# A change to a kernel

A Trainium2 kernel in raw Bass. Each change is traced through the code before it is run; then its result is given, and at the end why.

## The inputs

From the reference program:

~~~python
kernel_name = 'mk_perceiver_d4_seqx_r4_d57b8e'
~~~

The reference program's inputs, by name, type and shape:

~~~text
x: float32 [1, 128, 256]
ctx_1024: float32 [1, 12544, 256]
fside_SxS2_0: float32 [128, 12544]
fside_BxS2_0: float32 [1, 12544]
mask_BxS2_ik0: int32 [1, 12544]
mask_Bx1x1xS2_fk0: float32 [1, 1, 1, 12544]
L0_xattn_q_w: float32 [256, 256]
L0_xattn_q_b: float32 [256]
L0_xattn_k_w: float32 [256, 256]
L0_xattn_k_b: float32 [256]
L0_xattn_v_w: float32 [256, 256]
L0_xattn_v_b: float32 [256]
L0_attn_Wq: float32 [256, 256]
L0_attn_bq: float32 [256]
L0_attn_Wk: float32 [256, 256]
L0_attn_bk: float32 [256]
L0_attn_Wv: float32 [256, 256]
L0_attn_bv: float32 [256]
L0_ffn_Wg: float32 [256, 16]
L0_ffn_bg: float32 [16]
L0_ffn_w1: float32 [16, 256, 256]
L0_ffn_b1: float32 [16, 1]
L0_ffn_w2: float32 [16, 256, 256]
L0_ffn_b2: float32 [16, 1]
L0_ffn_w3: float32 [16, 256, 256]
L0_ffn_b3: float32 [16, 1]
L1_xattn_Wk: float32 [256, 256]
L1_xattn_bk: float32 [256]
L1_xattn_Wv: float32 [256, 256]
L1_xattn_bv: float32 [256]
L1_xattn_Wq: float32 [256, 256]
L1_xattn_bq: float32 [256]
L1_xattn_Wo: float32 [256, 256]
L1_xattn_bo: float32 [256]
L1_attn_Wq: float32 [256, 256]
L1_attn_Wk: float32 [256, 256]
L1_attn_Wv: float32 [256, 256]
L1_attn_Wb: float32 [256, 4]
L1_attn_conv_q_w: float32 [256, 4]
L1_attn_conv_k_w: float32 [256, 4]
L1_attn_conv_v_w: float32 [256, 4]
L1_attn_ms_w3: float32 [256, 3]
L1_attn_ms_w15: float32 [256, 15]
L1_attn_ms_w31: float32 [256, 31]
L1_attn_kernel_mix_w: float32 [192, 64]
L1_attn_channel_mixer_w: float32 [256, 256]
L1_attn_fusion_w1: float32 [268, 512]
L1_attn_fusion_b1: float32 [512]
L1_attn_fusion_w2: float32 [512, 12]
L1_attn_fusion_b2: float32 [12]
L1_attn_o_norm_w: float32 [64]
L1_attn_Wo: float32 [256, 256]
L1_ffn_gate_w: float32 [256, 8]
L1_ffn_w1: float32 [8, 256, 512]
L1_ffn_b1: float32 [8, 512]
L1_ffn_ln1_g: float32 [8, 512]
L1_ffn_ln1_b: float32 [8, 512]
L1_ffn_w2: float32 [8, 512, 256]
L1_ffn_b2: float32 [8, 256]
L1_ffn_ln_g: float32 [256]
L1_ffn_ln_b: float32 [256]
L2_xattn_wq: float32 [256, 256]
L2_xattn_bq: float32 [256]
L2_xattn_wk: float32 [256, 256]
L2_xattn_bk: float32 [256]
L2_xattn_wv: float32 [256, 256]
L2_xattn_bv: float32 [256]
L2_xattn_wo: float32 [256, 256]
L2_xattn_bo: float32 [256]
L2_attn_W: float32 [256, 768]
L2_ffn_w1: float32 [256, 1024]
L2_ffn_b1: float32 [1024]
L2_ffn_w2: float32 [1024, 256]
L2_ffn_b2: float32 [256]
L3_xattn_Wq: float32 [256, 256]
L3_xattn_bq: float32 [256]
L3_xattn_Wk: float32 [256, 256]
L3_xattn_bk: float32 [256]
L3_xattn_Wv: float32 [256, 256]
L3_xattn_bv: float32 [256]
L3_xattn_Wo: float32 [256, 256]
L3_xattn_bo: float32 [256]
L3_attn_ln_w: float32 [256]
L3_attn_ln_b: float32 [256]
L3_attn_w_qkv: float32 [768, 256]
L3_attn_w_out: float32 [256, 256]
L3_ffn_centroids: float32 [8, 256]
L3_ffn_ln_g: float32 [8, 256]
L3_ffn_ln_b: float32 [8, 256]
L3_ffn_w1: float32 [8, 1024, 256]
L3_ffn_b1: float32 [8, 1024]
L3_ffn_w2: float32 [8, 256, 1024]
L3_ffn_b2: float32 [8, 256]
~~~

## The kernel

This version passes the check below. Parts that the changes do not touch are left out, as marked.

~~~python
from contextlib import ExitStack
import numpy as np
import concourse.bass as bass
from concourse import mybir
F32 = mybir.dt.float32
I32 = mybir.dt.int32
F32R = mybir.dt.float32r
ALU = mybir.AluOpType
ACT = mybir.ActivationFunctionType
AX = mybir.AxisListType.X
P = 128
D = 256
DC = D // P
NKEYS = 12544
HX = 16
HD = D // HX
# ... lines 17 to 21 left out
    def sb(self, name, shape, dtype=F32):
        return self.stack.enter_context(self.nc.sbuf_tensor(f"{self.name}_{name}", shape, dtype))
    def ps(self, name, shape=(P, 512), dtype=F32):
        return self.stack.enter_context(self.nc.psum_tensor(f"{self.name}_{name}", list(shape), dtype))
    def sem(self, name):
        if name not in self.sems:
            self.sems[name] = self.nc.alloc_semaphore(f"{self.name}_{name}")
        return self.sems[name]
# ... lines 30 to 33 left out
KB = 512
NBLK = NKEYS // KB
# ... lines 36 to 40 left out
TURN_LAG = 4
COPY_LAG = 3
# ... lines 43 to 46 left out
ALPHA_STEP, OT_COPY_STEP, OUT_STEP, ADD_STEP = 0, 6, 8, 7
# ... lines 48 to 50 left out
def cross_attention(nc, st, name, w, mask_kind):
    m = Module(nc, name)
    sb, ps, sem = m.sb, m.ps, m.sem
    x, ident = st["x"], st["ident"]
# ... lines 55 to 59 left out
    xnT = sb("xnT", [P, DC, P])
    wq, wk, wv = (sb(n, [P, DC, D]) for n in ("wq", "wk", "wv"))
    wo = sb("wo", [P, DC, D]) if has_wo else None
# ... lines 63 to 67 left out
    SLOTS = 3
# ... lines 69 to 76 left out
    kT = sb("kT", [P, 2, 2, DC, KB], F32R)
# ... lines 78 to 80 left out
    mask = sb("mask", [P, 2, KB]) if mask_kind else None
# ... lines 82 to 98 left out
    LAST = NBLK
# ... lines 100 to 178 left out
                e.dma_start(wo[:], w["wo"].rearrange("(c p) n -> p c n", p=P)).then_inc(sem("out_weights"), 16)
# ... lines 180 to 325 left out
            e.wait_ge(sem("q_weights"), 32)
# ... lines 327 to 350 left out
            e.activation(rstd[:, 0:1], rstd[:, 1:2], ACT.Sqrt).then_inc(sem("root"), 1)
# ... lines 352 to 392 left out
            e.wait_ge(sem("k_weights"), 16)
# ... lines 394 to 398 left out
            e.wait_ge(sem("v_weights"), 16)
# ... lines 400 to 416 left out
            e.wait_ge(sem("root"), 1)
# ... lines 418 to 431 left out
            e.wait_ge(sem("k_weights"), 16)
# ... lines 433 to 437 left out
            e.wait_ge(sem("v_weights"), 16)
            low(wv[:], wv_part, "v_weights_high", "v_weights_split")
            k_low(0, 0, 1)
            e.wait_ge(sem("q_weights"), 32)
# ... lines 442 to 533 left out
SLOTS = 8
WAVES = 16
LAG = 7
RING = 3
GROUP = 64
MROWS = 112
TOP, MASK = 3 * HD, 3 * HD + 2
# ... lines 541 to 544 left out
    sb, ps, sem = m.sb, m.ps, m.sem
    x, ident = st["x"], st["ident"]
# ... lines 547 to 552 left out
    xnT = sb("xnT", [P, DC, P])
# ... lines 554 to 556 left out
    wo = sb("wo", [P, DC, D]) if has_wo else None
# ... lines 558 to 562 left out
    nat = sb("nat", [P, SLOTS, P])
    q_max = sb("q_max", [P, SLOTS, P], F32R)
    q_sub = sb("q_sub", [P, SLOTS, P], F32R)
    kT = sb("kT", [P, 2, 2, DC, KB2], F32R)
# ... lines 567 to 570 left out
    mask = sb("mask", [MROWS, MROWS]) if mask_kind else None
# ... lines 572 to 637 left out
                e.dma_start(raw[:], w["mask"].rearrange("o (a n) -> (o a) n", a=MROWS)).then_inc(sem("mask_loaded"), 16)
# ... lines 639 to 642 left out
                        allow_slow_non_contiguous=True).then_inc(sem("q_weights"), 16)
# ... lines 644 to 660 left out
                e.dma_start(wo[:], w["wo"].rearrange("(c p) n -> p c n", p=P)).then_inc(sem("out_weights"), 16)
# ... lines 662 to 812 left out
            e.wait_ge(sem("q_weights"), 32)
# ... lines 814 to 831 left out
            mm.then_inc(sem("q_turned"), 1)
# ... lines 833 to 901 left out
            e.activation(rstd[:, 0:1], rstd[:, 1:2], ACT.Sqrt).then_inc(sem("root"), 1)
            e.wait_ge(sem("k_weights"), 16)
# ... lines 904 to 906 left out
            e.wait_ge(sem("v_weights"), 16)
# ... lines 908 to 941 left out
            e.wait_ge(sem("root"), 1)
# ... lines 943 to 964 left out
            e.wait_ge(sem("q_turned"), 1)
# ... lines 966 to 1038 left out
def chain(e, sem):
    count = [0]
    def link(i):
        count[0] += 1
        i.then_inc(sem, 1)
        e.wait_ge(sem, count[0])
    return link
def norm_scratch(m, tag):
    return m.sb(f"{tag}_stats", [P, 6]), m.sb(f"{tag}_mean_var", [P, 2]), m.sb(f"{tag}_rstd", [P, 2])
def norm_vector(e, m, link, tag, scratch, src, out, eps=1e-5):
# ... lines 1049 to 1059 left out
def turn_chunks(e, ident, bank, src, chunks=DC):
    for c in range(chunks):
        i = e.transpose(bank[:, c * P:(c + 1) * P], src[:, c * P:(c + 1) * P], ident[:])
    return i
def project_turned(e, bank, w, xT, chunks_out=DC, at=0):
    for oc in range(chunks_out):
        for c in range(DC):
            i = e.matmul(bank[:, at + oc * P:at + (oc + 1) * P], w[:, c, oc * P:(oc + 1) * P], xT[:, c, :],
                         start=c == 0, stop=c == DC - 1)
    return i
def project_rows(e, out, xT, w, chunks=DC):
    for c in range(chunks):
        i = e.matmul(out, xT[:, c, :], w[:, c, :], start=c == 0, stop=c == chunks - 1)
    return i
def chunked(w):
    return w.rearrange("(c p) n -> p c n", p=P)
def one_head_attention(nc, st, name, w, kind):
    m = Module(nc, name)
    sb, ps, sem = m.sb, m.ps, m.sem
    x, ident = st["x"], st["ident"]
# ... lines 1080 to 1082 left out
    xn, xnT = sb("xn", [P, D]), sb("xnT", [P, DC, P])
    wq, wk, wv = (sb(n, [P, DC, D]) for n in ("wq", "wk", "wv"))
    bq, bk, bv = (sb("bq", [P, DC]), sb("bk", [P, DC]), sb("bv", [P, D])) if columns else (None, None, None)
    mask = sb("mask", [P, P])
    qT, kT, v = sb("qT", [P, DC, P]), sb("kT", [P, DC, P]), sb("v", [P, D])
# ... lines 1088 to 1091 left out
    loads = [(wq, chunked(w["wq"])), (wk, chunked(w["wk"])), (wv, chunked(w["wv"])), (mask, w["mask"])]
# ... lines 1093 to 1098 left out
                e.dma_start(t[:], src).then_inc(sem("weights"), 16)
# ... lines 1100 to 1104 left out
            e.wait_ge(sem("weights"), 16 * len(loads))
# ... lines 1106 to 1128 left out
            e.wait_ge(sem("weights"), 16 * len(loads))
# ... lines 1130 to 1146 left out
            e.wait_ge(sem("weights"), 16 * len(loads))
# ... lines 1148 to 1176 left out
def token_choice_experts(nc, st, name, w):
    m = Module(nc, name)
    sb, ps, sem = m.sb, m.ps, m.sem
    x, ident = st["x"], st["ident"]
    E, K, RING = 16, 64, 8
    scratch = norm_scratch(m, "ln")
    xn, xnT = sb("xn", [P, D]), sb("xnT", [P, DC, P])
    wg, bg = sb("wg", [P, DC, E]), sb("bg", [E, 1])
    b12, b3 = sb("b12", [P, 2, E]), sb("b3", [E, 1])
# ... lines 1186 to 1193 left out
    with nc.Block() as block:
# ... lines 1195 to 1241 left out
        def _(e):
# ... lines 1243 to 1245 left out
            for x_ in range(E):
# ... lines 1247 to 1250 left out
                e.activation(h1[:, x_ % 2].rearrange("p c n -> p (c n)"), p_h1[x_ % 2][:, 0:D], ACT.Relu,
                             bias=b12[:, 0, x_:x_ + 1]).then_inc(sem("h1_done"), 1)
# ... lines 1253 to 1255 left out
                e.activation(h2[:, x_ % 2].rearrange("p c n -> p (c n)"), p_h2[x_ % 2][:, 0:D], ACT.Relu,
                             bias=b12[:, 1, x_:x_ + 1]).then_inc(sem("h2_done"), 1)
        @block.vector
        def _(e):
# ... lines 1260 to 1271 left out
            for k in range(K // 8):
                src = prob if k == 0 else left
# ... lines 1274 to 1287 left out
def top_two_experts(nc, st, name, w):
    m = Module(nc, name)
    sb, ps, sem = m.sb, m.ps, m.sem
    x, ident = st["x"], st["ident"]
    E, H = 8, 512
    HC = H // P
    scratch, scratch2 = norm_scratch(m, "ln"), norm_scratch(m, "out")
    xn, xnT = sb("xn", [P, D]), sb("xnT", [P, DC, P])
# ... lines 1296 to 1313 left out
    with nc.Block() as block:
# ... lines 1315 to 1332 left out
        def _(e):
# ... lines 1334 to 1339 left out
            for x_ in range(E):
# ... lines 1341 to 1344 left out
                for c in range(DC):
                    i = e.matmul(p_h[x_ % 2][:], xnT[:, c, :], w1[:, x_, c, :], start=False, stop=c == DC - 1)
# ... lines 1347 to 1351 left out
            def second(x_):
                e.wait_ge(sem("activated"), x_ + 1)
# ... lines 1354 to 1356 left out
                project_rows(e, p_y[x_ % 2][:, 0:D], a[:, x_ % 2], w2[:, x_], HC).then_inc(sem("y_made"), 1)
            for x_ in range(E):
                e.wait_ge(sem("h_normed"), x_ + 1)
                if x_ >= 2:
                    e.wait_ge(sem("activated"), x_ - 1)
                turn_chunks(e, ident, p_t[x_ % 2], h[:, x_], HC).then_inc(sem("h_turned"), 1)
# ... lines 1363 to 1366 left out
        def _(e):
            norm_scalar(e, m, "ln", scratch)
            e.wait_ge(sem("low"), 1)
            e.activation(gates[:, 0:E], logits[:], ACT.Exp, bias=low[:, 0:1], accum_out=total[:]).then_inc(sem("exped"), 1)
            for x_ in range(E):
                e.wait_ge(sem("h_made"), x_ + 1)
                e.copy(h[:, x_], p_h[x_ % 2][:]).then_inc(sem("h_copied"), 1)
            e.wait_ge(sem("h_vars"), 1)
            e.activation(rstd[:, 0, :], rstd[:, 1, :], ACT.Sqrt).then_inc(sem("h_roots"), 1)
            e.wait_ge(sem("small_weights"), 112)
            for x_ in range(E):
# ... lines 1378 to 1380 left out
                for c in range(HC):
                    i = e.activation(a[:, x_ % 2, c, :], p_t[x_ % 2][:, c * P:(c + 1) * P], ACT.Gelu,
                                     bias=b1n[:, x_, c:c + 1], scale=g1[:, x_, c:c + 1])
                i.then_inc(sem("activated"), 1)
            norm_scalar(e, m, "out", scratch2)
        @block.vector
        def _(e):
            link = chain(e, sem("vector_chain"))
            norm_vector(e, m, link, "ln", scratch, x[:], xn[:])
            e.wait_ge(sem("xn_turned"), 1)
            e.tensor_copy(xnT[:].rearrange("p c n -> p (c n)"), p_x[:, 0:D]).then_inc(sem("xnT_copied"), 1)
            e.wait_ge(sem("gated"), 1)
            link(e.tensor_copy(logits[:], p_g[:, 0:E]))
            link(e.tensor_reduce(low[:], logits[:], AX, ALU.max))
            e.tensor_scalar(low[:], low[:], -1.0, None, ALU.mult).then_inc(sem("low"), 1)
            e.wait_ge(sem("exped"), 1)
            link(e.reciprocal(inv[:], total[:]))
# ... lines 1398 to 1404 left out
            link(e.reciprocal(inv[:], total[:]))
# ... lines 1406 to 1419 left out
            link(e.reciprocal(rstd[:, 1, :], rstd[:, 0, :]))
            for x_ in range(E):
                e.tensor_scalar(h[:, x_], h[:, x_], mean_var[:, x_, 0:1], rstd[:, 1, x_:x_ + 1],
                                ALU.subtract, ALU.mult).then_inc(sem("h_normed"), 1)
            for x_ in range(E):
                e.wait_ge(sem("y_made"), x_ + 1)
                if x_:
                    e.wait_ge(sem("y_added"), x_)
                e.scalar_tensor_tensor(acc[:], p_y[x_ % 2][:, 0:D], weight[:, x_:x_ + 1], acc[:],
                                       ALU.mult, ALU.add).then_inc(sem("y_added"), 1)
            e.wait_ge(sem("y_added"), E)
            norm_vector(e, m, link, "out", scratch2, acc[:], y[:])
            e.wait_ge(sem("out_normed"), 1)
            e.wait_ge(sem("small_weights"), 112)
            link(e.tensor_tensor(y[:], y[:], out_g[:], ALU.mult))
            link(e.tensor_tensor(y[:], y[:], out_b[:], ALU.add))
            e.tensor_tensor(x[:], x[:], y[:], ALU.add)
# ... lines 1437 to 1457 stand in the diff
    fb1 = sb("fb1", [P, HC])
    fw2, fb2 = sb("fw2", [P, HC, G]), sb("fb2", [P, G])
    onorm, wo = sb("onorm", [P, HW]), sb("wo", [P, DC, D])
    below = sb("below", [P, LEVELS, P])
# ... lines 1462 to 1472 stand in the diff
    AT, BT = sb("AT", [P, NH, P]), sb("BT", [P, 2, NH, P])
    X, XT, Y = sb("X", [P, NH, P]), sb("XT", [P, NH, P]), sb("Y", [P, NH, P])
    locT = sb("locT", [P, NH, P])
    u = sb("u", [P, NH, HW])
    mixedT = sb("mixedT", [P, DC, P])
    branch = sb("branch", [P, 3, NH, HW])
    absmean = sb("absmean", [P, 3, NH])
    absT = sb("absT", [G, P])
    hid = sb("hid", [P, HC, P])
    lg, mx, den, inv = sb("lg", [P, NH, 3]), sb("mx", [P, NH]), sb("den", [P, NH]), sb("inv", [P, NH])
# ... lines 1483 to 1576 stand in the diff
            project_rows(e, bank[2][:, 0:D], oT, wo).then_inc(sem("out_made"), 1)
# ... lines 1578 to 1606 stand in the diff
            e.activation(oinv[:, 0, :], oinv[:, 1, :], ACT.Sqrt).then_inc(sem("o_roots"), 1)
        @block.vector
        def _(e):
            link = chain(e, sem("vector_chain"))
# ... lines 1611 to 1674 stand in the diff
                        src, tap, dst = vpad[:, c, at:at + P], taps[s][:, c, j:j + 1], ms[:, s, c, :]
# ... lines 1676 to 1711 stand in the diff
            e.tensor_tensor(lg[:], lg[:], mx[:].unsqueeze(2).broadcast_to([P, NH, 3]), ALU.subtract).then_inc(sem("lg_shifted"), 1)
            e.wait_ge(sem("wts_exp"), 1)
            link(e.tensor_reduce(den[:], wts[:], AX, ALU.add))
            link(e.reciprocal(inv[:], den[:]))
            link(e.tensor_tensor(wts[:], wts[:], inv[:].unsqueeze(2).broadcast_to([P, NH, 3]), ALU.mult))
            for j in range(3):
                ww = wts[:, :, j:j + 1].broadcast_to([P, NH, HW])
                if j == 0:
                    link(e.tensor_tensor(o[:], branch[:, j], ww, ALU.mult))
                else:
                    link(e.tensor_tensor(part[:], branch[:, j], ww, ALU.mult))
                    link(e.tensor_tensor(o[:], o[:], part[:], ALU.add))
            link(e.tensor_tensor(part[:], o[:], o[:], ALU.mult))
            link(e.tensor_reduce(oss[:], part[:], AX, ALU.add))
            e.tensor_scalar(oinv[:, 1, :], oss[:], 1.0 / HW, 1e-5, ALU.mult, ALU.add).then_inc(sem("o_squares"), 1)
            e.wait_ge(sem("o_roots"), 1)
            link(e.reciprocal(oinv[:, 1, :], oinv[:, 0, :]))
            link(e.tensor_tensor(o[:], o[:], oinv[:, 1, :].unsqueeze(2).broadcast_to([P, NH, HW]), ALU.mult))
            e.tensor_tensor(o[:], o[:], onorm[:].unsqueeze(1).broadcast_to([P, NH, HW]), ALU.mult).then_inc(sem("o_done"), 1)
            e.wait_ge(sem("o_turned"), 1)
            e.tensor_copy(flat(oT), bank[1][:, 0:D]).then_inc(sem("oT_copied"), 1)
# ... lines 1733 to 1735 left out
STEP = 256.0
MAGIC = 1.5 * 2.0 ** 23
def rounded_ffn(nc, st, name, w):
    m = Module(nc, name)
    sb, ps, sem = m.sb, m.ps, m.sem
    x, ident = st["x"], st["ident"]
    F = 1024
    FC, H = F // P, F // 2
    scratch = norm_scratch(m, "ln")
    xn, xnT = sb("xn", [P, D]), sb("xnT", [P, DC, P])
# ... lines 1746 to 1748 left out
    quarter, warm = sb("quarter", [P, 1]), sb("warm", [P, 1])
# ... lines 1750 to 1756 left out
    with nc.Block() as block:
        @block.sync
        def _(e):
            for half in range(2):
                e.dma_start(w1[:, :, half * H:(half + 1) * H],
                            chunked(w["w1"])[:, :, half * H:(half + 1) * H]).then_inc(sem(f"w1_loaded_{half}"), 16)
            e.dma_start(b1[:], w["b1"].rearrange("o (c p) -> (o p) c", p=P),
                        allow_slow_non_contiguous=True).then_inc(sem("b1_loaded"), 16)
            e.dma_start(w2[:], chunked(w["w2"])).then_inc(sem("w2_loaded"), 16)
            e.dma_start(b2[:], w["b2"]).then_inc(sem("w2_loaded"), 16)
        @block.gpsimd
        def _(e):
            e.memset(quarter[:], 0.25).then_inc(sem("quarter"), 1)
# ... lines 1770 to 1773 left out
        def _(e):
            e.wait_ge(sem("ln_normed"), 1)
            turn_chunks(e, ident, p_x, xn).then_inc(sem("xn_turned"), 1)
            e.wait_ge(sem("xnT_copied"), 1)
            for pair in range(4):
                if pair % 2 == 0:
                    e.wait_ge(sem(f"w1_loaded_{pair // 2}"), 16)
                for n in range(2):
                    f = slice((2 * pair + n) * P, (2 * pair + n + 1) * P)
                    for k in range(DC):
                        i = e.matmul(p_h[pair][:, n * P:(n + 1) * P], w1[:, k, f], xnT[:, k, :], start=k == 0, stop=k == DC - 1)
# ... lines 1785 to 1793 left out
        def _(e):
            norm_scalar(e, m, "ln", scratch)
            e.wait_ge(sem("quarter"), 1)
            e.activation(warm[:], quarter[:], ACT.Gelu).then_inc(sem("warmed"), 1)
            e.wait_ge(sem("b1_scaled"), 1)
            def evacuate(pair):
                e.wait_ge(sem("h_made"), pair + 1)
                for n in range(2):
                    fc = 2 * pair + n
                    e.activation(h[:, fc // 4, fc % 4 * P:(fc % 4 + 1) * P], p_h[pair][:, n * P:(n + 1) * P], ACT.Identity,
                                 bias=b1_steps[:, fc:fc + 1], scale=STEP).then_inc(sem("h_out"), 1)
# ... lines 1805 to 1844 left out
def window_attention(nc, st, name, w):
    m = Module(nc, name)
    sb, ps, sem = m.sb, m.ps, m.sem
    x, ident = st["x"], st["ident"]
    NH, HW = 4, 64
# ... lines 1850 to 1852 left out
    wqkv, wo = sb("wqkv", [P, DC, 3 * D]), sb("wo", [P, DC, D])
    cos, sin = sb("cos", [P, HW]), sb("sin", [P, HW])
    mask = sb("mask", [P, P])
    qk = sb("qk", [P, 2 * NH, HW])
# ... lines 1857 to 1865 left out
    loads = ((ln_w, w["ln_w"]), (ln_b, w["ln_b"]), (wqkv, chunked(w["wqkv"])), (wo, chunked(w["wo"])),
             (cos, w["cos"]), (sin, w["sin"]), (mask, w["mask"]))
    with nc.Block() as block:
# ... lines 1869 to 1871 left out
                e.dma_start(t[:], src).then_inc(sem("weights"), 16)
# ... lines 1873 to 1911 left out
        def _(e):
# ... lines 1913 to 1917 left out
            e.wait_ge(sem("weights"), 16 * len(loads))
# ... lines 1919 to 1924 left out
            over = lambda t, a, b: t[:, a:b].unsqueeze(1).broadcast_to([P, 2 * NH, b - a])
            H = HW // 2
# ... lines 1927 to 1951 left out
def nearest_expert(nc, st, name, w):
    m = Module(nc, name)
    sb, ps, sem = m.sb, m.ps, m.sem
    x, ident = st["x"], st["ident"]
    E, F, RING = 8, 1024, 4
    FC = F // P
    scratch, scratch2 = norm_scratch(m, "ln"), norm_scratch(m, "ln2")
    xn, xnT, xh, xhT = sb("xn", [P, D]), sb("xnT", [P, DC, P]), sb("xh", [P, D]), sb("xhT", [P, DC, P])
# ... lines 1960 to 2096 left out
            e.dma_start(st["ident"][:], a["c_ident"]).then_inc(m.sem("loaded"), 16)
# ... lines 2098 to 2129 left out
        w.update(mixer=a["L1_attn_channel_mixer_w"], fw1=a["L1_attn_fusion_w1"], fb1=a["L1_attn_fusion_b1"],
                 fw2=a["L1_attn_fusion_w2"], fb2=a["L1_attn_fusion_b2"], onorm=a["L1_attn_o_norm_w"],
                 below=a["c_below"], causalT=a["c_upper"])
# ... lines 2133 to 2199 left out
    mix = a["L1_attn_kernel_mix_w"].reshape(3, 64, 64).transpose(1, 0, 2)
# ... lines 2201 to 2232 left out
~~~

## The check

Each version is built for the chip and then run in the instruction-level simulator with its race detector on. The run must end, and the outputs must be finite and agree with the reference within bounds. A version can fail by a data race, a semaphore race, a deadlock, NaN or inf, wrong values, a read of memory that it has not written, or a refusal by the build. The simulator fills memory that was never written with NaN and refuses most reads of bytes that still belong to an earlier tile.

## Change 1, to the kernel above

~~~diff
--- before.py
+++ after.py
@@ -1437,21 +1437,25 @@
     m.end()
 TAPS = (3, 15, 31)
 LEAD = max(TAPS) - 1
+DIAG_AT = (0, 16, 31, 47, 62)
 def delta_rule_attention(nc, st, name, w):
     m = Module(nc, name)
     sb, ps, sem = m.sb, m.ps, m.sem
     x, ident = st["x"], st["ident"]
     NH, HW = 4, 64
     LEVELS = 7
+    LAST = LEVELS - 1
     H2 = 2 * D
     HC = H2 // P
     G = 3 * NH
+    Q, K, V = 0, 1, 2
     scratch = norm_scratch(m, "ln")
     xn, xnT = sb("xn", [P, D]), sb("xnT", [P, DC, P])
     wqkv = sb("wqkv", [P, 3, DC, D])
     wb = sb("wb", [P, DC, NH])
     short = sb("short", [P, 3, DC, 4])
     taps = [sb(f"taps{n}", [P, DC, n]) for n in TAPS]
+    diag = sb("diag", [P, DC, TAPS[2], P])
     mix = sb("mix", [P, 2, 3, HW])
     mixer = sb("mixer", [P, DC, D])
     fw1, fw1b = sb("fw1", [P, DC, H2]), sb("fw1b", [G, H2])
@@ -1462,11 +1466,12 @@
     causalT = sb("causalT", [P, P])
     pre = sb("pre", [P, 3, DC, 3 + P])
     conv = sb("conv", [P, 3, DC, P])
+    tapped = sb("tapped", [P, DC, P])
     act = sb("act", [P, 3, DC, P])
     vpad = sb("vpad", [P, DC, LEAD + P])
     ms = sb("ms", [P, 3, DC, P])
-    nat = sb("nat", [P, 3, NH, HW])
-    sq, ss, root, scl = sb("sq", [P, 2, NH, HW]), sb("ss", [P, 2 * NH]), sb("root", [P, 2 * NH]), sb("scl", [P, 2 * NH])
+    nat = sb("nat", [P, 2, NH, HW])
+    sq, ss, root, scl = sb("sq", [P, NH, HW]), sb("ss", [P, 2, NH]), sb("root", [P, 2, NH]), sb("scl", [P, 2, NH])
     beta = sb("beta", [P, NH])
     kb, vb = sb("kb", [P, NH, HW]), sb("vb", [P, NH, HW])
     qT, kT, kbT = sb("qT", [P, DC, P]), sb("kT", [P, DC, P]), sb("kbT", [P, DC, P])
@@ -1483,94 +1488,194 @@
     wts = sb("wts", [P, NH, 3])
     o, part, oss, oinv = sb("o", [P, NH, HW]), sb("part", [P, NH, HW]), sb("oss", [P, NH]), sb("oinv", [P, 2, NH])
     oT = sb("oT", [P, DC, P])
+    nothing = sb("nothing", [1, 2 * D])
     bank = [ps(f"bank{i}") for i in range(8)]
     flat = lambda t: t[:].rearrange("p a b -> p (a b)")
-    loads = [(wqkv[:, i], chunked(w[n])) for i, n in enumerate(("Wq", "Wk", "Wv"))]
-    loads += [(wb[:], chunked(w["Wb"])), (short[:], w["short"])]
-    first_loads = len(loads)
-    loads += [(t[:], w[f"ms{n}"]) for t, n in zip(taps, TAPS)]
-    loads += [(mix[:], w["mix"]), (mixer[:], chunked(w["mixer"])), (fw1[:], chunked(w["fw1"][0:D, :])),
-              (fw1b[:], w["fw1"][D:D + G, :]), (fb1[:], w["fb1"]), (fw2[:], chunked(w["fw2"])), (fb2[:], w["fb2"]),
-              (onorm[:], w["onorm"]), (wo[:], chunked(w["Wo"])), (below[:], w["below"]), (causalT[:], w["causalT"])]
-    FIRST, ALL = 16 * first_loads, 16 * (len(loads) - first_loads)
+    loop_loads = [(below[:], w["below"]), (taps[0][:], w["ms3"]), (taps[1][:], w["ms15"]),
+                  (fw1[:], chunked(w["fw1"][0:D, :])), (causalT[:], w["causalT"])]
+    last_loads = [(mix[:], w["mix"]), (mixer[:], chunked(w["mixer"])),
+                  (fw1b[:], w["fw1"][D:D + G, :]), (fb1[:], w["fb1"]), (fw2[:], chunked(w["fw2"])), (fb2[:], w["fb2"]),
+                  (onorm[:], w["onorm"]), (wo[:], chunked(w["Wo"]))]
+    LOOP, ALL = 16 * len(loop_loads), 16 * len(last_loads)
     def half(h):
         return slice(HW * (h % 2), HW * (h % 2) + HW), h // 2
     with nc.Block() as block:
         @block.sync
         def _(e):
-            for n, (t, src) in enumerate(loads):
-                e.dma_start(t, src).then_inc(sem("first_weights" if n < first_loads else "weights"), 16)
+            e.dma_start(wqkv[:, K], chunked(w["Wk"])).then_inc(sem("k_weights"), 16)
+            e.dma_start(short[:], w["short"]).then_inc(sem("short_loaded"), 16)
+            e.dma_start(taps[2][:], w["ms31"]).then_inc(sem("taps_loaded"), 16)
+            e.dma_start(wb[:], chunked(w["Wb"])).then_inc(sem("beta_weights"), 16)
+            for t, src in loop_loads:
+                e.dma_start(t, src).then_inc(sem("loop_weights"), 16)
+            for t, src in last_loads:
+                e.dma_start(t, src).then_inc(sem("weights"), 16)
         @block.gpsimd
         def _(e):
+            link = chain(e, sem("pool_chain"))
+            e.memset(nothing[:], 0.0).then_inc(sem("pads"), 1)
             e.memset(pre[:, :, :, 0:3], 0.0).then_inc(sem("pads"), 1)
             e.memset(vpad[:, :, 0:LEAD], 0.0).then_inc(sem("pads"), 1)
+            def spread_taps(g):
+                first, last = DIAG_AT[g], DIAG_AT[g + 1]
+                c, at = divmod(first, TAPS[2])
+                n = last - first
+                e.tensor_tensor(diag[:, c, at:at + n, :], ident[:].unsqueeze(1).broadcast_to([P, n, P]),
+                                taps[2][:, c, at:at + n].unsqueeze(2).broadcast_to([P, n, P]),
+                                ALU.mult).then_inc(sem("diag_made"), 1)
+            e.wait_ge(sem("taps_loaded"), 16)
+            spread_taps(0)
+            e.wait_ge(sem("short_loaded"), 16)
+            e.wait_ge(sem("pre_copied"), 3)
+            for j in range(4):
+                src = pre[:, Q, :, j:j + P]
+                over = short[:, Q, :, j:j + 1].broadcast_to([P, DC, P])
+                if j == 0:
+                    link(e.tensor_tensor(conv[:, Q], src, over, ALU.mult))
+                else:
+                    link(e.tensor_tensor(tapped[:], src, over, ALU.mult))
+                    link(e.tensor_tensor(conv[:, Q], conv[:, Q], tapped[:], ALU.add))
+            e.nop().then_inc(sem("q_convolved"), 1)
+            for g in range(1, 4):
+                spread_taps(g)
         @block.tensor
         def _(e):
+            def spread(first, last):
+                for k in range(first, last):
+                    if k in DIAG_AT:
+                        e.wait_ge(sem("diag_made"), DIAG_AT.index(k) + 1)
+                    c, j = divmod(k, TAPS[2])
+                    t = e.matmul(bank[5][:, c * P:(c + 1) * P], diag[:, c, j, :], vpad[:, c, j:j + P],
+                                 start=j == 0, stop=j == TAPS[2] - 1)
+                return t
+            e.wait_ge(sem("pads"), 3)
             e.wait_ge(sem("ln_normed"), 1)
             turn_chunks(e, ident, bank[0], xn).then_inc(sem("xn_turned"), 1)
             e.wait_ge(sem("xnT_copied"), 1)
-            e.wait_ge(sem("first_weights"), FIRST)
-            for i in range(3):
-                project_turned(e, bank[1 + i], wqkv[:, i], xnT).then_inc(sem("qkv_made"), 1)
+            e.wait_ge(sem("k_weights"), 16)
+            project_turned(e, bank[2], wqkv[:, K], xnT).then_inc(sem("qkv_made"), 1)
+            e.wait_ge(sem("v_weights"), 16)
+            project_turned(e, bank[3], wqkv[:, V], xnT).then_inc(sem("qkv_made"), 1)
+            e.wait_ge(sem("q_weights"), 16)
+            project_turned(e, bank[1], wqkv[:, Q], xnT).then_inc(sem("qkv_made"), 1)
+            e.wait_ge(sem("beta_weights"), 16)
             project_rows(e, bank[0][:, 0:NH], xnT, wb).then_inc(sem("beta_made"), 1)
-            for i in range(3):
-                e.wait_ge(sem("activated"), i + 1)
-                for c in range(DC):
-                    t = e.transpose(bank[4 + i // 2][:, (i % 2) * D + c * P:(i % 2) * D + (c + 1) * P],
-                                    act[:, i, c, :], ident[:])
-                t.then_inc(sem("qkv_turned"), 1)
-            for n, (src, b) in enumerate(((nat[:, 1], 1), (kb[:], 2), (nat[:, 0], 3))):
-                e.wait_ge(sem("rows_ready"), n + 1)
-                turn_chunks(e, ident, bank[b], src.rearrange("p a b -> p (a b)")).then_inc(sem("rows_turned"), 1)
-            e.wait_ge(sem("turned_copied"), 3)
+            e.wait_ge(sem("k_activated"), 1)
+            for c in range(DC):
+                t = e.transpose(bank[4][:, c * P:(c + 1) * P], act[:, K, c, :], ident[:])
+            t.then_inc(sem("k_turned"), 1)
+            e.wait_ge(sem("v_activated"), 1)
+            for c in range(DC):
+                t = e.transpose(bank[5][:, c * P:(c + 1) * P], act[:, V, c, :], ident[:])
+            t.then_inc(sem("v_turned"), 1)
+            e.wait_ge(sem("pre_copied"), 3)
+            e.wait_ge(sem("k_rows"), 1)
+            turn_chunks(e, ident, bank[1], nat[:, K].rearrange("p a b -> p (a b)")).then_inc(sem("k_rows_turned"), 1)
+            e.wait_ge(sem("kb_rows"), 1)
+            turn_chunks(e, ident, bank[2], flat(kb)).then_inc(sem("kb_rows_turned"), 1)
+            e.wait_ge(sem("kT_copied"), 1)
+            e.wait_ge(sem("kbT_copied"), 1)
+            for h in range(NH):
+                r, c = half(h)
+                t = e.matmul(bank[2 + h % 2][:, (h // 2) * P:(h // 2 + 1) * P], kT[r, c, :], kbT[r, c, :],
+                             start=True, stop=True)
+            t.then_inc(sem("A_made"), 1)
+            e.wait_ge(sem("vpad_made"), 1)
             e.wait_ge(sem("branch_copied"), 1)
-            for out, a, b in ((2, kT, kbT), (6, kT, qT)):
-                for h in range(NH):
-                    r, c = half(h)
-                    t = e.matmul(bank[out + h % 2][:, (h // 2) * P:(h // 2 + 1) * P], a[r, c, :], b[r, c, :],
-                                 start=True, stop=True)
-                t.then_inc(sem("products"), 1)
-            for level in range(LEVELS):
-                e.wait_ge(sem("B_masked"), level + 1)
+            spread(0, 6)
+            e.wait_ge(sem("first_XT"), 1)
+            for h in range(NH):
+                t = e.transpose(bank[1][:, h * P:(h + 1) * P], XT[:, h, :], ident[:])
+            t.then_inc(sem("first_X_turned"), 1)
+            spread(6, 10)
+            for level in range(1, LEVELS):
+                if level == 1:
+                    e.wait_ge(sem("first_B_masked"), 1)
+                    e.wait_ge(sem("first_X_copied"), 1)
+                else:
+                    e.wait_ge(sem("X_updated"), level - 1)
                 for h in range(NH):
                     t = e.matmul(bank[4][:, h * P:(h + 1) * P], BT[:, level % 2, h, :], X[:, h, :], start=True, stop=True)
                 t.then_inc(sem("BX_made"), 1)
-                e.wait_ge(sem("BX_copied"), level + 1)
-                for h in range(NH):
-                    t = e.matmul(bank[1][:, h * P:(h + 1) * P], XT[:, h, :], Y[:, h, :], start=True, stop=True)
-                t.then_inc(sem("XBX_made"), 1)
+                if level == 1:
+                    spread(10, 16)
+                elif level == 2:
+                    e.wait_ge(sem("q_activated"), 1)
+                    for c in range(DC):
+                        t = e.transpose(bank[6][:, c * P:(c + 1) * P], act[:, Q, c, :], ident[:])
+                    t.then_inc(sem("q_turned"), 1)
+                    spread(16, 21)
+                elif level == 3:
+                    spread(26, 32)
+                elif level == 4:
+                    e.wait_ge(sem("q_rows"), 1)
+                    turn_chunks(e, ident, bank[6], nat[:, Q].rearrange("p a b -> p (a b)")).then_inc(sem("q_rows_turned"), 1)
+                    spread(37, 42)
+                elif level == 5:
+                    spread(47, 54)
+                else:
+                    spread(54, 62).then_inc(sem("long_made"), 1)
+                e.wait_ge(sem("BX_copied"), level)
+                if level > 1:
+                    e.wait_ge(sem("XT_updated"), level - 1)
+                if level < LAST:
+                    for h in range(NH):
+                        t = e.matmul(bank[1][:, h * P:(h + 1) * P], XT[:, h, :], Y[:, h, :], start=True, stop=True)
+                    t.then_inc(sem("XBX_made"), 1)
                 for h in range(NH):
                     t = e.matmul(bank[0][:, h * P:(h + 1) * P], Y[:, h, :], XT[:, h, :], start=True, stop=True)
                 t.then_inc(sem("XBXT_made"), 1)
-            e.wait_ge(sem("X_updated"), LEVELS)
-            for h in range(NH):
-                t = e.matmul(bank[4][:, h * HW:(h + 1) * HW], XT[:, h, :], vb[:, h, :], start=True, stop=True)
-            t.then_inc(sem("u_made"), 1)
+                if level == 1:
+                    e.wait_ge(sem("loop_weights"), LOOP)
+                    e.matmul(bank[7][:], nothing[:, 0:P], nothing[:], start=True, stop=False)
+                    for oc in range(HC):
+                        for c in range(DC):
+                            e.matmul(bank[7][:, oc * P:(oc + 1) * P], fw1[:, c, oc * P:(oc + 1) * P], xnT[:, c, :],
+                                     start=False, stop=False)
+                elif level == 2:
+                    spread(21, 26)
+                elif level == 3:
+                    spread(32, 37)
+                elif level == 4:
+                    spread(42, 47)
+                elif level == 5:
+                    e.wait_ge(sem("qT_copied"), 1)
+                    for h in range(NH):
+                        r, c = half(h)
+                        t = e.matmul(bank[2 + h % 2][:, (h // 2) * P:(h // 2 + 1) * P], kT[r, c, :], qT[r, c, :],
+                                     start=True, stop=True)
+                    t.then_inc(sem("loc_made"), 1)
             e.wait_ge(sem("weights"), ALL)
+            e.wait_ge(sem("loc_copied"), 1)
             e.wait_ge(sem("ms_made"), 1)
+            e.wait_ge(sem("long_copied"), 1)
             for unit in range(12):
                 h, j, scale, chunk, side = unit // 3, unit % 3, unit // 4, unit // 2 % 2, unit % 2
                 rows, c = half(h)
                 t = e.matmul(bank[2][rows, c * P:(c + 1) * P], mix[:, side, j, :], ms[:, scale, chunk, :],
                              start=j == 0, stop=j == 2)
             t.then_inc(sem("mixed"), 1)
+            e.wait_ge(sem("XT_updated"), LAST)
+            for h in range(NH):
+                t = e.matmul(bank[4][:, h * HW:(h + 1) * HW], XT[:, h, :], vb[:, h, :], start=True, stop=True)
+            t.then_inc(sem("u_made"), 1)
+            e.wait_ge(sem("mixed_copied"), 1)
+            project_rows(e, bank[3][:, 0:D], mixedT, mixer).then_inc(sem("ms_out"), 1)
             e.wait_ge(sem("u_copied"), 1)
             for h in range(NH):
-                t = e.matmul(bank[5][:, h * HW:(h + 1) * HW], locT[:, h, :], u[:, h, :], start=True, stop=True)
+                t = e.matmul(bank[6][:, h * HW:(h + 1) * HW], locT[:, h, :], u[:, h, :], start=True, stop=True)
             t.then_inc(sem("delta_made"), 1)
-            e.wait_ge(sem("mixed_copied"), 1)
-            project_rows(e, bank[3][:, 0:D], mixedT, mixer).then_inc(sem("ms_out"), 1)
             e.wait_ge(sem("means_made"), 1)
             e.transpose(bank[6][0:G, 0:P], absmean[:].rearrange("p a b -> p (a b)"), ident[:]).then_inc(sem("means_turned"), 1)
             e.wait_ge(sem("absT_copied"), 1)
             for oc in range(HC):
-                for c in range(DC):
-                    e.matmul(bank[7][:, oc * P:(oc + 1) * P], fw1[:, c, oc * P:(oc + 1) * P], xnT[:, c, :],
-                             start=c == 0, stop=False)
-                t = e.matmul(bank[7][:, oc * P:(oc + 1) * P], fw1b[:, oc * P:(oc + 1) * P], absT[:], start=False, stop=True)
+                t = e.matmul(bank[7][:, oc * P:(oc + 1) * P], fw1b[:, oc * P:(oc + 1) * P], absT[:],
+                             start=False, stop=oc == HC - 1)
             t.then_inc(sem("hid_made"), 1)
-            e.wait_ge(sem("hid_done"), 1)
-            project_rows(e, bank[0][:, 0:G], hid, fw2, HC).then_inc(sem("logits_made"), 1)
+            for c in range(HC):
+                e.wait_ge(sem("hid_done"), c + 1)
+                t = e.matmul(bank[0][:, 0:G], hid[:, c, :], fw2[:, c, :], start=c == 0, stop=c == HC - 1)
+            t.then_inc(sem("logits_made"), 1)
             e.wait_ge(sem("o_done"), 1)
             turn_chunks(e, ident, bank[1], flat(o)).then_inc(sem("o_turned"), 1)
             e.wait_ge(sem("oT_copied"), 1)
@@ -1578,29 +1683,53 @@
         @block.scalar
         def _(e):
             norm_scalar(e, m, "ln", scratch)
-            e.wait_ge(sem("pads"), 2)
-            for i in range(3):
-                e.wait_ge(sem("qkv_made"), i + 1)
-                e.copy(pre[:, i, :, 3:3 + P], bank[1 + i][:, 0:D].rearrange("p (c n) -> p c n", c=DC)).then_inc(sem("pre_copied"), 1)
+            e.dma_start(wqkv[:, V], chunked(w["Wv"])).then_inc(sem("v_weights"), 16)
+            e.dma_start(wqkv[:, Q], chunked(w["Wq"])).then_inc(sem("q_weights"), 16)
+            e.wait_ge(sem("pads"), 3)
+            for n, (i, b) in enumerate(((K, 2), (V, 3), (Q, 1))):
+                e.wait_ge(sem("qkv_made"), n + 1)
+                e.copy(pre[:, i, :, 3:3 + P], bank[b][:, 0:D].rearrange("p (c n) -> p c n", c=DC)).then_inc(sem("pre_copied"), 1)
             e.wait_ge(sem("beta_made"), 1)
             e.activation(beta[:], bank[0][:, 0:NH], ACT.Sigmoid).then_inc(sem("beta_done"), 1)
-            for i in range(3):
-                e.wait_ge(sem("convolved"), i + 1)
-                e.activation(act[:, i], conv[:, i], ACT.Sigmoid).then_inc(sem("sigmoids"), 1)
-            e.wait_ge(sem("squares"), 1)
-            e.activation(root[:], ss[:], ACT.Sqrt).then_inc(sem("roots"), 1)
-            for n, (dst, b) in enumerate(((kT, 1), (kbT, 2), (qT, 3))):
-                e.wait_ge(sem("rows_turned"), n + 1)
-                e.copy(flat(dst), bank[b][:, 0:D]).then_inc(sem("turned_copied"), 1)
+            e.wait_ge(sem("k_convolved"), 1)
+            e.activation(act[:, K], conv[:, K], ACT.Sigmoid).then_inc(sem("k_sigmoid"), 1)
+            e.wait_ge(sem("v_convolved"), 1)
+            e.activation(act[:, V], conv[:, V], ACT.Sigmoid).then_inc(sem("v_sigmoid"), 1)
+            e.wait_ge(sem("k_squares"), 1)
+            e.activation(root[:, K], ss[:, K], ACT.Sqrt).then_inc(sem("k_roots"), 1)
+            e.wait_ge(sem("k_rows_turned"), 1)
+            e.copy(flat(kT), bank[1][:, 0:D]).then_inc(sem("kT_copied"), 1)
+            e.wait_ge(sem("kb_rows_turned"), 1)
+            e.copy(flat(kbT), bank[2][:, 0:D]).then_inc(sem("kbT_copied"), 1)
+            e.wait_ge(sem("A_made"), 1)
+            for odd in (1, 0):
+                if odd == 0:
+                    e.wait_ge(sem("even_masked"), 1)
+                e.copy(AT[:, odd:NH:2, :], bank[2 + odd][:, 0:D].rearrange("p (c n) -> p c n", c=2)).then_inc(sem("AT_copied"), 1)
+            e.wait_ge(sem("first_X_turned"), 1)
+            e.copy(flat(X), bank[1][:]).then_inc(sem("first_X_copied"), 1)
+            for level in range(1, LEVELS):
+                e.wait_ge(sem("BX_made"), level)
+                e.copy(flat(Y), bank[4][:]).then_inc(sem("BX_copied"), 1)
+                if level == 1:
+                    e.wait_ge(sem("q_convolved"), 1)
+                    e.activation(act[:, Q], conv[:, Q], ACT.Sigmoid).then_inc(sem("q_sigmoid"), 1)
+                elif level == 2:
+                    e.wait_ge(sem("q_squares"), 1)
+                    e.activation(root[:, Q], ss[:, Q], ACT.Sqrt).then_inc(sem("q_roots"), 1)
+                elif level == 4:
+                    e.wait_ge(sem("q_rows_turned"), 1)
+                    e.copy(flat(qT), bank[6][:, 0:D]).then_inc(sem("qT_copied"), 1)
+            e.wait_ge(sem("long_made"), 1)
+            e.copy(ms[:, 2].rearrange("p c n -> p (c n)"), bank[5][:, 0:D]).then_inc(sem("long_copied"), 1)
             e.wait_ge(sem("mixed"), 1)
             e.copy(flat(mixedT), bank[2][:, 0:D]).then_inc(sem("mixed_copied"), 1)
             e.wait_ge(sem("ms_out"), 1)
             e.copy(branch[:, 0].rearrange("p a b -> p (a b)"), bank[3][:, 0:D]).then_inc(sem("ms_copied"), 1)
+            e.wait_ge(sem("weights"), ALL)
             e.wait_ge(sem("hid_made"), 1)
-            e.wait_ge(sem("weights"), ALL)
             for c in range(HC):
-                t = e.activation(hid[:, c, :], bank[7][:, c * P:(c + 1) * P], ACT.Gelu, bias=fb1[:, c:c + 1])
-            t.then_inc(sem("hid_done"), 1)
+                e.activation(hid[:, c, :], bank[7][:, c * P:(c + 1) * P], ACT.Gelu, bias=fb1[:, c:c + 1]).then_inc(sem("hid_done"), 1)
             e.wait_ge(sem("lg_shifted"), 1)
             e.activation(wts[:], lg[:], ACT.Exp).then_inc(sem("wts_exp"), 1)
             e.wait_ge(sem("o_squares"), 1)
@@ -1611,64 +1740,74 @@
             norm_vector(e, m, link, "ln", scratch, x[:], xn[:])
             e.wait_ge(sem("xn_turned"), 1)
             e.tensor_copy(flat(xnT), bank[0][:, 0:D]).then_inc(sem("xnT_copied"), 1)
-            e.wait_ge(sem("first_weights"), FIRST)
-            for i in range(3):
-                e.wait_ge(sem("pre_copied"), i + 1)
-                for j in range(4):
+            e.wait_ge(sem("short_loaded"), 16)
+            short_done = 0
+            def short_taps(i, first, last):
+                nonlocal short_done
+                for j in range(first, last):
                     for c in range(DC):
                         src, tap, dst = pre[:, i, c, j:j + P], short[:, i, c, j:j + 1], conv[:, i, c, :]
                         t = e.tensor_scalar(dst, src, tap, None, ALU.mult) if j == 0 else \
                             e.scalar_tensor_tensor(dst, src, tap, dst, ALU.mult, ALU.add)
-                        if j < 3:
-                            t.then_inc(sem("short_conv"), 1)
-                        if j < 3 and c == DC - 1:
-                            e.wait_ge(sem("short_conv"), 2 * (3 * i + j + 1))
-                        if j == 3:
-                            t.then_inc(sem("convolved_part"), 1)
-                e.wait_ge(sem("convolved_part"), 2 * (i + 1))
-                e.nop().then_inc(sem("convolved"), 1)
-            for i in range(3):
-                e.wait_ge(sem("sigmoids"), i + 1)
-                e.tensor_tensor(act[:, i], act[:, i], conv[:, i], ALU.mult).then_inc(sem("activated"), 1)
-            e.wait_ge(sem("activated"), 3)
-            e.wait_ge(sem("pads"), 2)
-            link(e.tensor_copy(vpad[:, :, LEAD:LEAD + P], act[:, 2]))
-            e.wait_ge(sem("qkv_turned"), 2)
-            qk = nat[:, 0:2].rearrange("p i h d -> p (i h d)")
-            link(e.tensor_copy(qk, bank[4][:]))
-            link(e.tensor_tensor(sq[:].rearrange("p i h d -> p (i h d)"), qk, qk, ALU.mult))
-            link(e.tensor_reduce(ss[:], sq[:].rearrange("p i h d -> p (i h) d"), AX, ALU.add))
-            e.tensor_scalar(ss[:], ss[:], 1e-6, None, ALU.add).then_inc(sem("squares"), 1)
-            e.wait_ge(sem("qkv_turned"), 3)
-            link(e.tensor_copy(branch[:, 2].rearrange("p a b -> p (a b)"), bank[5][:, 0:D]))
-            e.nop().then_inc(sem("branch_copied"), 1)
-            e.wait_ge(sem("roots"), 1)
-            link(e.reciprocal(scl[:], root[:]))
-            n8 = nat[:, 0:2].rearrange("p i h d -> p (i h) d")
-            link(e.tensor_tensor(n8, n8, scl[:].unsqueeze(2).broadcast_to([P, 2 * NH, HW]), ALU.mult))
-            e.nop().then_inc(sem("rows_ready"), 1)
+                        t.then_inc(sem("short_conv"), 1)
+                    short_done += DC
+                    e.wait_ge(sem("short_conv"), short_done)
+            def norm_squares(i):
+                link(e.tensor_tensor(flat(sq), nat[:, i].rearrange("p a b -> p (a b)"),
+                                     nat[:, i].rearrange("p a b -> p (a b)"), ALU.mult))
+                link(e.tensor_reduce(ss[:, i], sq[:], AX, ALU.add))
+            def scaled_rows(i):
+                link(e.reciprocal(scl[:, i], root[:, i]))
+                return e.tensor_tensor(nat[:, i], nat[:, i], scl[:, i].unsqueeze(2).broadcast_to([P, NH, HW]), ALU.mult)
+            e.wait_ge(sem("pre_copied"), 1)
+            short_taps(K, 0, 4)
+            e.nop().then_inc(sem("k_convolved"), 1)
+            e.wait_ge(sem("pre_copied"), 2)
+            short_taps(V, 0, 1)
+            e.wait_ge(sem("k_sigmoid"), 1)
+            e.tensor_tensor(act[:, K], act[:, K], conv[:, K], ALU.mult).then_inc(sem("k_activated"), 1)
+            short_taps(V, 1, 4)
+            e.nop().then_inc(sem("v_convolved"), 1)
+            e.wait_ge(sem("k_turned"), 1)
+            link(e.tensor_copy(nat[:, K].rearrange("p a b -> p (a b)"), bank[4][:, 0:D]))
+            norm_squares(K)
+            e.tensor_scalar(ss[:, K], ss[:, K], 1e-6, None, ALU.add).then_inc(sem("k_squares"), 1)
+            e.wait_ge(sem("v_sigmoid"), 1)
+            e.tensor_tensor(act[:, V], act[:, V], conv[:, V], ALU.mult).then_inc(sem("v_activated"), 1)
+            e.wait_ge(sem("k_roots"), 1)
+            scaled_rows(K).then_inc(sem("k_rows"), 1)
+            e.wait_ge(sem("k_rows"), 1)
             e.wait_ge(sem("beta_done"), 1)
             over = beta[:].unsqueeze(2).broadcast_to([P, NH, HW])
-            e.tensor_tensor(kb[:], nat[:, 1], over, ALU.mult).then_inc(sem("rows_ready"), 1)
+            e.tensor_tensor(kb[:], nat[:, K], over, ALU.mult).then_inc(sem("kb_rows"), 1)
+            e.wait_ge(sem("v_activated"), 1)
+            e.wait_ge(sem("pads"), 3)
+            e.tensor_copy(vpad[:, :, LEAD:LEAD + P], act[:, V]).then_inc(sem("vpad_made"), 1)
+            e.wait_ge(sem("v_turned"), 1)
+            e.tensor_copy(branch[:, 2].rearrange("p a b -> p (a b)"), bank[5][:, 0:D]).then_inc(sem("branch_copied"), 1)
+            e.wait_ge(sem("branch_copied"), 1)
             link(e.tensor_tensor(vb[:], branch[:, 2], over, ALU.mult))
-            e.nop().then_inc(sem("rows_ready"), 1)
-            e.wait_ge(sem("weights"), ALL)
-            for n, (dst, out) in enumerate(((AT, 2), (locT, 6))):
-                e.wait_ge(sem("products"), n + 1)
-                for odd in range(2):
-                    d = dst[:, odd:NH:2, :]
-                    s = bank[out + odd][:, 0:D].rearrange("p (c n) -> p c n", c=2)
-                    if n == 0:
-                        link(e.tensor_copy(d, s))
-                    else:
-                        link(e.tensor_tensor(d, s, causalT[:].unsqueeze(1).broadcast_to([P, 2, P]), ALU.mult))
-            idents = ident[:].unsqueeze(1).broadcast_to([P, NH, P])
-            link(e.tensor_copy(X[:], idents))
-            link(e.tensor_copy(XT[:], idents))
-            every_tap = [(s, j) for s, n in enumerate(TAPS) for j in range(n)]
-            per_level = -(-len(every_tap) // LEVELS)
+            e.wait_ge(sem("loop_weights"), LOOP)
+            def mask(level):
+                return below[:, level, :].unsqueeze(1).broadcast_to([P, NH, P])
+            e.wait_ge(sem("A_made"), 1)
+            for odd in range(2):
+                s = bank[2 + odd][:, 0:D].rearrange("p (c n) -> p c n", c=2)
+                if odd:
+                    e.wait_ge(sem("AT_copied"), 1)
+                e.tensor_tensor(BT[:, 0, odd:NH:2, :], s, below[:, 0, :].unsqueeze(1).broadcast_to([P, 2, P]),
+                                ALU.mult).then_inc(sem("odd_masked" if odd else "even_masked"), 1)
+            e.wait_ge(sem("even_masked"), 1)
+            e.wait_ge(sem("odd_masked"), 1)
+            e.tensor_tensor(XT[:], ident[:].unsqueeze(1).broadcast_to([P, NH, P]), BT[:, 0], ALU.subtract).then_inc(sem("first_XT"), 1)
+            e.wait_ge(sem("AT_copied"), 2)
+            e.tensor_tensor(BT[:, 1], AT[:], mask(1), ALU.mult).then_inc(sem("first_B_masked"), 1)
+            every_tap = [(s, j) for s in range(2) for j in range(TAPS[s])]
+            ms_done = 0
             def convolve(first, last):
-                for k in range(first, min(last, len(every_tap))):
+                nonlocal ms_done
+                e.wait_ge(sem("vpad_made"), 1)
+                for k in range(first, last):
                     s, j = every_tap[k]
                     at = LEAD - (TAPS[s] - 1) + j
                     for c in range(DC):
@@ -1676,36 +1815,61 @@
                         i = e.tensor_scalar(dst, src, tap, None, ALU.mult) if j == 0 else \
                             e.scalar_tensor_tensor(dst, src, tap, dst, ALU.mult, ALU.add)
                         i.then_inc(sem("ms_taps"), 1)
-                    e.wait_ge(sem("ms_taps"), 2 * (k + 1))
-            def quarter(level):
-                link(e.tensor_tensor(BT[:, level % 2], AT[:], below[:, level, :].unsqueeze(1).broadcast_to([P, NH, P]), ALU.mult))
-            quarter(0)
-            for level in range(LEVELS):
-                e.nop().then_inc(sem("B_masked"), 1)
-                start = level * per_level
-                convolve(start, start + 3)
-                e.wait_ge(sem("BX_made"), level + 1)
-                e.tensor_copy(flat(Y), bank[4][:]).then_inc(sem("BX_copied"), 1)
-                if level + 1 < LEVELS:
-                    quarter(level + 1)
-                convolve(start + 3, start + per_level)
-                e.wait_ge(sem("XBX_made"), level + 1)
-                e.wait_ge(sem("XBXT_made"), level + 1)
-                link(e.tensor_tensor(flat(X), flat(X), bank[1][:], ALU.subtract))
-                link(e.tensor_tensor(flat(XT), flat(XT), bank[0][:], ALU.subtract))
-                e.nop().then_inc(sem("X_updated"), 1)
-            e.nop().then_inc(sem("ms_made"), 1)
+                    ms_done += DC
+                    e.wait_ge(sem("ms_taps"), ms_done)
+            def mean_size(j):
+                return e.tensor_reduce(absmean[:, j, :], branch[:, j], AX, ALU.add, apply_absolute_value=True)
+            for level in range(1, LEVELS):
+                if level < LAST:
+                    if level == 1:
+                        e.wait_ge(sem("first_XT"), 1)
+                    else:
+                        e.wait_ge(sem("BX_made"), level - 1)
+                    link(e.tensor_tensor(BT[:, (level + 1) % 2], AT[:], mask(level + 1), ALU.mult))
+                if level == 1:
+                    convolve(0, 1)
+                elif level == 2:
+                    convolve(1, 2)
+                    e.wait_ge(sem("q_turned"), 1)
+                    link(e.tensor_copy(nat[:, Q].rearrange("p a b -> p (a b)"), bank[6][:, 0:D]))
+                    norm_squares(Q)
+                    e.tensor_scalar(ss[:, Q], ss[:, Q], 1e-6, None, ALU.add).then_inc(sem("q_squares"), 1)
+                elif level == 3:
+                    convolve(2, 4)
+                    e.wait_ge(sem("q_roots"), 1)
+                    scaled_rows(Q).then_inc(sem("q_rows"), 1)
+                elif level == 4:
+                    convolve(4, 8)
+                elif level == 5:
+                    convolve(8, 13)
+                else:
+                    convolve(13, 18)
+                    e.nop().then_inc(sem("ms_made"), 1)
+                    e.wait_ge(sem("loc_made"), 1)
+                    for odd in range(2):
+                        s = bank[2 + odd][:, 0:D].rearrange("p (c n) -> p c n", c=2)
+                        link(e.tensor_tensor(locT[:, odd:NH:2, :], s, causalT[:].unsqueeze(1).broadcast_to([P, 2, P]), ALU.mult))
+                    e.nop().then_inc(sem("loc_copied"), 1)
+                if level < LAST:
+                    e.wait_ge(sem("XBX_made"), level)
+                    e.tensor_tensor(flat(X), flat(X), bank[1][:], ALU.subtract).then_inc(sem("X_updated"), 1)
+                e.wait_ge(sem("XBXT_made"), level)
+                e.tensor_tensor(flat(XT), flat(XT), bank[0][:], ALU.subtract).then_inc(sem("XT_updated"), 1)
+                if level == 1:
+                    e.wait_ge(sem("q_sigmoid"), 1)
+                    e.tensor_tensor(act[:, Q], act[:, Q], conv[:, Q], ALU.mult).then_inc(sem("q_activated"), 1)
+            link(mean_size(2))
             e.wait_ge(sem("u_made"), 1)
             e.tensor_copy(flat(u), bank[4][:, 0:D]).then_inc(sem("u_copied"), 1)
+            e.wait_ge(sem("ms_copied"), 1)
+            link(mean_size(0))
             e.wait_ge(sem("delta_made"), 1)
-            link(e.tensor_copy(branch[:, 1].rearrange("p a b -> p (a b)"), bank[5][:, 0:D]))
-            e.wait_ge(sem("ms_copied"), 1)
-            b12 = branch[:].rearrange("p i h d -> p (i h) d")
-            link(e.tensor_reduce(absmean[:].rearrange("p i h -> p (i h)"), b12, AX, ALU.add, apply_absolute_value=True))
-            link(e.tensor_scalar(absmean[:], absmean[:], 1.0 / HW, None, ALU.mult))
+            link(e.tensor_copy(branch[:, 1].rearrange("p a b -> p (a b)"), bank[6][:, 0:D]))
+            link(mean_size(1))
             e.nop().then_inc(sem("means_made"), 1)
             e.wait_ge(sem("means_turned"), 1)
-            e.tensor_copy(absT[:], bank[6][0:G, 0:P]).then_inc(sem("absT_copied"), 1)
+            e.tensor_scalar(absT[:], bank[6][0:G, 0:P], 1.0 / HW, None, ALU.mult).then_inc(sem("absT_copied"), 1)
+            e.wait_ge(sem("weights"), ALL)
             e.wait_ge(sem("logits_made"), 1)
             link(e.tensor_tensor(lg[:].rearrange("p h j -> p (h j)"), bank[0][:, 0:G], fb2[:], ALU.add))
             link(e.tensor_reduce(mx[:], lg[:], AX, ALU.max))
~~~

### Trace

1. Hunks in order.
- Hunk 1: adds `DIAG_AT = (0, 16, 31, 47, 62)`, `LAST = 6`, `Q, K, V = 0, 1, 2`, and `diag` [128, 2, 31, 128].
- Hunk 2: adds `tapped`; `nat` shrinks to [P, 2, NH, HW], `sq` to [P, NH, HW]; `ss`, `root`, `scl` become [P, 2, NH].
- Hunk 3: adds `nothing` [1, 512]; splits the loads over new semaphores; GpSimd builds `diag` and the Q convolution; the TensorE program is reordered over banks 0 to 7.
- Hunk 4: ScalarE issues the Wv and Wq DMAs and takes the `AT`, `X`, `Y`, `qT`, `ms[:, 2]` copies.
- Hunk 5: the VectorE front half is split by K, V, Q; level 0 becomes `XT = ident - BT[:, 0]`.
- Hunk 6: the VectorE level loop runs 1 to 6; means are taken per branch; the 1/HW scale moves to `absT`.

2. Load counts. `pads` has three increments and every wait is for 3. `LOOP` = 80 for five loads, `ALL` = 128 for eight; both are full counts. The other DMA semaphores carry one DMA each and are waited at 16. `below`, `taps[0]`, `taps[1]`, `causalT` are read on VectorE after `wait_ge(sem("loop_weights"), LOOP)`; `fw1` on TensorE after the same wait. `diag` adds 2·31·128·4 = 31,744 bytes per partition; the total cannot be formed, since other allocations are left out.

3. `diag`. `spread_taps` gives g=0: c=0, taps 0..15; g=1: c=0, 16..30; g=2: c=1, 0..15; g=3: c=1, 16..30. All are in range. The `spread` ranges in issue order are 0-6, 6-10, 10-16, 16-21, 21-26, 26-32, 32-37, 37-42, 42-47, 47-54, 54-62, which is contiguous. Waits fall at k=0, 16, 31, 47 for values 1 to 4. The `start=True` at k=31 clears the bits of bank 5, but chunk 0 ended at k=30 and keeps its data. `vpad[:, c, j:j + P]` matches the old `at = LEAD - 30 + j = j`. The earlier reader of bank 5 is covered by `branch_copied` 1 before `spread(0, 6)`.

4. GpSimd Q convolution. It reads `pre[:, Q]` after `pre_copied` 3, and ScalarE waited `pads` 3 before that copy. Each op is followed by a `link` wait, so the `nop` on `q_convolved` follows a completed add. All operands are in SBUF.

5. Bank 7. The zero matmul with `nothing[:, 0:P]` against `nothing[:]` writes 128 × 512 with `start=True`, so all bits are set and the data is 0. The `fw1` and `fw1b` matmuls add with `start=False`. No other `start=True` hits bank 7. The shapes are legal: contraction 1, 512 columns.

6. Banks 2 and 3 after `A_made`. VectorE reads bank 2 while ScalarE reads bank 3; ScalarE waits `even_masked` for bank 2 and VectorE waits `AT_copied` 1 for bank 3. The level 5 write follows `first_B_masked`, which follows `AT_copied` 2. The `mixed` write waits `loc_copied`, and `ms_out` on bank 3 comes after it. These close.

7. Level 0. The old step gave `X = I - Y` with `Y = BT^T`, and `XT = I - BT`. The new `XT` equals that, and `X` is its transpose through bank 1. The transpose overwrites bank 1 after `kT_copied`; the level 1 `XBX` write follows `first_X_copied`. VectorE's in-place update of `X` follows `XBX_made` 1 and so ScalarE's write.

8. `BT` reads by TensorE. Level 1 reads slot 1 after `first_B_masked`. Level L ≥ 2 reads slot L%2 after `X_updated` L−1; VectorE writes that slot with a `link` in trip L−1 before the `X_updated` instruction. For L=6 that is `X_updated` 5, which trip 5 gives.

9. `BT` overwrites by VectorE. Does the write of slot (L+1)%2 follow the last read? Trip 1 writes slot 0 after `first_XT`, its only reader. Trip 2 writes slot 1 after `BX_made` 1, the level 1 read. Trip 5 writes slot 0 after `BX_made` 4. Each wait names the right reader.

10. `Y`. ScalarE overwrites `Y` at level L after `BX_made` L. The last readers are the `XBX` and `XBXT` matmuls of level L−1, issued before `BX` of level L. The Trainium skill, TensorE: Matmul & The Clock Gate, states that matmuls start and end in program order, so `BX_made` L covers them. Bank 4 is rewritten after the `BX_copied` L−1 wait.

11. Banks 1 and 0 in the loop. `XBX` at level L follows `X_updated` L−1, the read of bank 1. `XBXT` follows `XT_updated` L−1, the read of bank 0 and the write of `XT`. The `XT` update waits `XBXT_made` L, after both matmul groups that read `XT`. Successive in-place updates are chained through these TensorE semaphores. `u` waits `XT_updated` 6, the full count.

12. Bank 6. `q_turned` at level 2 is read by VectorE with a `link` before `q_rows`, which the level 4 transpose waits for. `delta` follows the level 5 wait on `qT_copied`. The means transpose waits `means_made`, a `nop` after linked instructions.

13. VectorE neighbours. `act[:, K] *= conv[:, K]` waits `k_sigmoid`. `norm_squares(Q)` rewrites `sq` after the linked K reduce. `ss[:, i] + 1e-6` follows a linked reduce. `vb` follows `branch_copied` 1. `link(mean_size(2))` reads `branch[:, 2]`, already waited. `convolve` covers 0..18 = 3 + 15 taps, each with an `ms_taps` wait, so `ms_made` follows completed writes. `nat` is indexed only by 0 and 1.

14. Is there a cycle? TensorE at level 2 waits `q_activated`, given at the end of VectorE trip 1 after `q_sigmoid`; ScalarE gives that after `BX_made` 1 and `q_convolved`, both earlier. VectorE trip 2 waits `q_turned`, issued before `XBX` 2. ScalarE at level 2 waits `q_squares` after its `Y` copy; VectorE gives it before waiting `XBX_made` 2. `q_roots` precedes trip 3, and `q_rows` precedes its use at level 4. `loc_made` comes at level 5, and VectorE needs it in trip 6. In the tail TensorE waits `ms_made`, `loc_copied`, `long_copied`, all given without `mixed`. No wait closes a loop.

15. Tail values. Summing absolute values per branch and scaling after the transpose equals the old mean. `hid_done` counts 1 to 4 from in-order ScalarE activations, and the logits group on bank 0 starts at c=0 after `XT_updated` 6. All `fw1b` matmuls end before `hid_made`.

16. Weighing. No step reached a fault. The riskiest new access is ScalarE's overwrite of `Y`, closed by `e.wait_ge(sem("BX_made"), level)` together with matmul order; next is the `BT` slot reuse, closed by `wait_ge(sem("BX_made"), level - 1)`. The SBUF total with `diag` stays unsummed. The version is expected to pass.

Verdict before the run: it passes the check (chance of passing: 77 in 100).

### Result

The version passed the check. It also gave the right result on a Trainium2 chip.

## Why change 1 passed

A near version failed with a data race:

~~~text
RaceCondition: Single-core race (core 0)
WRITE(L1a_BT) without proper synchronization with prior op READ(L1a_BT) which is DVE instruction #2282, but this WRITE is only synchronized with DVE instructions through #2281.
Prior Instruction I-13944 : DVE TensorTensor wait:S[L1a_odd_masked]>=1 out=[dt.float32@L1a_XT_set:[[512, 128], [1, 512]]] in=[dt.float32@net_ident_set:[[128, 128], [0, 4], [1, 128]], dt.float32@L1a_BT_set:[[1024, 128], [1, 512]]] op=AluOpType.subtract  update:S[L1a_first_XT]++1
[cut]
~~~

From that version to this one (the hunks that bear on the fault; 7 others are left out):

~~~diff
--- before.py
+++ after.py
@@ -1818,5 +1822,7 @@
             for level in range(1, LEVELS):
                 if level < LAST:
-                    if level > 1:
+                    if level == 1:
+                        e.wait_ge(sem("first_XT"), 1)
+                    else:
                         e.wait_ge(sem("BX_made"), level - 1)
                     link(e.tensor_tensor(BT[:, (level + 1) % 2], AT[:], mask(level + 1), ALU.mult))
~~~

The closest point is the reuse of `BT` slot 0 on VectorE. The instruction `e.tensor_tensor(XT[:], ..., BT[:, 0], ALU.subtract).then_inc(sem("first_XT"), 1)` reads slot 0. Trip 1 of the level loop then writes `BT[:, (level + 1) % 2]`, and (1 + 1) % 2 is slot 0 again. The line that keeps this right is `if level == 1: e.wait_ge(sem("first_XT"), 1)`.

The near version had only `if level > 1:`, so trip 1 wrote with no wait on that read. Its message names the reader: I-13944, DVE instruction #2282, which updates `L1a_first_XT`. The write was synchronized only through #2281. The writer's text is cut; the printed repair adds its wait on `first_XT` just before the trip 1 mask multiply, the first write to slot 0 after that read.

The rule comes from the message: on VectorE a write needs synchronization that covers the earlier read, here a semaphore wait, even on the same engine, and queue order does not count. The Trainium skill, VectorE: DVE Perf Modes, measures stale data for a same-engine read after a write; it gives no measurement for a write after a read. No chip result is given for the near version: not run.

The kernel before the change was protected differently: each `quarter` write after the first, `quarter(0)`, followed a wait on `BX_made`, and no VectorE instruction read `BT`.

The trace in hindsight. The forecast was right. Step 9 decided it: "Trip 1 writes slot 0 after `first_XT`" is the wait that the near version lacked. The recounts hold: `LOOP` 80, `ALL` 128, `diag` 31,744 bytes, `spread` covering 0 to 62. Step 16 ranked the `Y` overwrite first and closed the `BT` reuse with the `BX_made` wait alone; the near version's run points at the `first_XT` branch. The SBUF total, open in steps 2 and 16 because allocations are left out, is settled: the build accepted it. Step 10 rested on matmul program order, and the race detector raised nothing there.

To carry over. To check when a first trip is peeled out of a loop over a two-slot buffer: find who reads the slot in the peeled part, and check that the loop's first overwrite waits on that reader's semaphore or on another that covers the read, also when both run on VectorE, where an explicit drain between the two serves too.
